# A change to a kernel

A Trainium2 kernel in raw Bass. Each change is traced through the code before it is run; then its result is given, and at the end why.

## The kernel

This version passes the check below. Parts that the changes do not touch are left out, as marked.

~~~python
from contextlib import ExitStack
import itertools
import math
import numpy as np
import concourse.bass as bass
from concourse import mybir
ALU = mybir.AluOpType
ACT = mybir.ActivationFunctionType
AX = mybir.AxisListType
F32 = mybir.dt.float32
F32R = mybir.dt.float32r
BF16 = mybir.dt.bfloat16
I32 = mybir.dt.int32
U8 = mybir.dt.uint8
P = 128
S = 64
B2 = 2
H = 16
DH = P // H
RING = 4
EPS = 1e-5
MASKED = -(2.0 ** 100)
APART = -(2.0 ** 120)
IN_RANGE = "at most four places of 384 columns, added up from products of 0 or 1 with 0, 384, 768 and 1152"
def wait(eng, sem, n, last=None):
    if isinstance(n, int):
        if last is not None:
            n = min(n, last)
        if n <= 0:
            return
    eng.wait_ge(sem, n)
def run_steps(eng, count, depth, ring, step):
    for i in range(count + depth):
        step(i, i % ring)
def rel_bucket(rp, buckets=32, max_distance=128):
    nb = buckets // 2
    out = (rp > 0).astype(np.int32) * nb
    rp = np.abs(rp)
    exact = nb // 2
    large = exact + (np.log(np.maximum(rp, 1).astype(np.float32) / np.float32(exact))
                     / np.float32(math.log(max_distance / exact)) * np.float32(nb - exact)).astype(np.int32)
    return out + np.where(rp < exact, rp, np.minimum(large, nb - 1))
class Core:
    pass
def allocate(c, nc, ctx, NT):
    c.nc, c.NT = nc, NT
    c.sb = lambda name, shape, dt=F32: ctx.enter_context(nc.sbuf_tensor(name, shape, dt))
    c.x = c.sb("x_all", [P, NT, P])
    c.stats = c.sb("ln_stats", [P, NT, 6])
    c.rstd = c.sb("ln_rstd", [P, NT])
    c.nmr = c.sb("ln_neg_mean_rstd", [P, NT])
    c.ln_tmp = c.sb("ln_tmp", [P, 3, NT])
    c.ident = c.sb("ident", [P, P])
    c.ident_bf = c.sb("ident_bf", [P, P], BF16)
    c.head_of_row = c.sb("head_of_row", [P, 4])
    c.batch_of_row = c.sb("batch_of_row", [P, P], BF16)
def load_x(c, x_dram, parts, sems, rel=None, first=None):
    NT = c.NT
    CH = 8
    NQ = NT // CH
    first = first or NQ
    with ExitStack() as ctx:
        block = ctx.enter_context(c.nc.Block())
        landed = c.landed = [sems(f"x_landed{q}") for q in range(NQ)]
        stats_made, weights_landed, made = sems("x_stats_made"), sems("weights_landed"), sems("const_made")
        if rel:
            table = ctx.enter_context(c.nc.sbuf_tensor("rel_table", [H, 32], F32))
            line = ctx.enter_context(c.nc.sbuf_tensor("rel_line", [H, 2 * S], F32))
            flip = ctx.enter_context(c.nc.sbuf_tensor("rel_flip_f32", [P, P], F32))
            loaded, lined, written, flipped = (sems("rel_" + n) for n in ("loaded", "lined", "written", "flipped"))
            buckets = [int(v) for v in rel_bucket(np.arange(2 * S - 1) - (S - 1))] + [0]
            runs = [(v, len(list(same))) for v, same in itertools.groupby(buckets)]
        def chunk(eng, q):
            eng.dma_start(c.x[:, q * CH:(q + 1) * CH, :],
                          x_dram[q * CH * P:(q + 1) * CH * P, :].rearrange("(t p) d -> p t d", p=P)
                          ).then_inc(landed[q], 16)
        @block.sync
# ... lines 78 to 83 stand in the diff
                act.dma_start(table[:, :], rel["dram"]).then_inc(loaded, 16)
            for dst, src in parts:
                act.dma_start(dst, src).then_inc(weights_landed, 16)
            for q in range(NQ - 2, NQ):
                chunk(act, q)
            if parts:
                act.wait_ge(weights_landed, 16 * len(parts))
        @block.gpsimd
        def _(pool):
            run = chain(pool, made)
            run(pool.memset(c.ident[:, :], 0.0))
            run(pool.affine_select(out=c.ident[:, :], in_=c.ident[:, :], compare_op=ALU.not_equal, fill=1.0,
                                   base=0, pattern=[[-1, P]], channel_multiplier=1))
            run(pool.tensor_copy(c.ident_bf[:, :], c.ident[:, :]))
            run(pool.memset(c.head_of_row[:, :], 1.0))
            run(pool.memset(c.batch_of_row[:, :], 1.0))
            for g in range(4):
                part = c.head_of_row[32 * g:32 * g + 32, :]
                run(pool.affine_select(out=part, in_=part, compare_op=ALU.is_ge, fill=0.0,
                                       base=0, pattern=[[-8, 4]], channel_multiplier=1))
                run(pool.affine_select(out=part, in_=part, compare_op=ALU.is_ge, fill=0.0,
                                       base=7, pattern=[[8, 4]], channel_multiplier=-1))
            for g in range(4):
                part = c.batch_of_row[32 * g:32 * g + 32, :]
                run(pool.affine_select(out=part, in_=part, compare_op=ALU.is_ge, fill=0.0,
                                       base=0, pattern=[[1, P]], channel_multiplier=-S))
                run(pool.affine_select(out=part, in_=part, compare_op=ALU.is_ge, fill=0.0,
                                       base=S - 1, pattern=[[-1, P]], channel_multiplier=S))
            if rel:
                run = chain(pool, flipped)
                run(pool.memset(flip[:, :], 0.0))
                for total in (S - 1, S - 1 + S, S - 1 + P):
# ... lines 116 to 126 stand in the diff
                dve.wait_ge(loaded, 16)
                at = 0
                for bucket, n in runs:
                    dve.tensor_copy(line[:, at:at + n], table[:, bucket:bucket + 1].broadcast_to([H, n])
                                    ).then_inc(lined, 1)
                    at += n
            for q in range(first):
                dve.wait_ge(landed[q], 16)
                for t in range(q * CH, (q + 1) * CH):
                    dve.bn_stats(c.stats[:, t, :], c.x[:, t, :]).then_inc(stats_made, 1)
            dve.wait_ge(stats_made, first * CH)
def spread_relative(sp, rel, spread):
    for b in range(B2):
        sp.dma_start(rel["bias"][S * b:S * b + S, :, :],
                     bass.AP(rel["scratch"].tensor, 0, [[1, S], [2 * S, H], [1, S]])).then_inc(spread, 16)
def split_relative(pool, rel, spread, made):
    bias, high, parts = rel["bias"], rel["high"], rel["parts"]
    pool.wait_ge(spread, 16 * B2)
    pool.tensor_copy(parts[0:S, :, :], bias[0:S, :, :]).then_inc(made, 1)
    pool.tensor_copy(high[S:P, :, :], bias[S:P, :, :]).then_inc(made, 1)
    pool.wait_ge(made, 2)
    pool.tensor_tensor(parts[S:P, :, :], bias[S:P, :, :], high[S:P, :, :], ALU.subtract).then_inc(made, 1)
    pool.wait_ge(made, 3)
class Scales:
    def __init__(self, c, name, sems, den=None, times=None, tiles=None):
        self.tiles = slice(0, tiles or c.NT)
        self.c, self.den, self.times = c, den, times
        self.step, self.var_made, self.root_made = sems(name + "_ln"), sems(name + "_var"), sems(name + "_root")
        self.made = sems(name + "_scales")
        self.eps_made = None if den is None else sems(name + "_eps")
        self.times_made = None if times is None else sems(name + "_times")
    def vector(self, dve):
        c, st, step = self.c, self.c.stats[:, self.tiles, :], self.step
        rstd, nmr = c.rstd[:, self.tiles], c.nmr[:, self.tiles]
        mean_e, m2_e, mean_o, m2_o = st[:, :, 1], st[:, :, 2], st[:, :, 4], st[:, :, 5]
        mean, diff, var = (c.ln_tmp[:, j, self.tiles] for j in range(3))
        dve.tensor_tensor(diff, mean_e, mean_o, ALU.subtract).then_inc(step, 1)
        dve.tensor_tensor(var, m2_e, m2_o, ALU.add).then_inc(step, 1)
        dve.wait_ge(step, 1)
        dve.scalar_tensor_tensor(out=diff, in0=diff, scalar=P / 4.0, in1=diff,
                                 op0=ALU.mult, op1=ALU.mult).then_inc(step, 1)
        dve.tensor_tensor(mean, mean_e, mean_o, ALU.add).then_inc(step, 1)
        dve.wait_ge(step, 3)
        dve.tensor_tensor(var, var, diff, ALU.add).then_inc(step, 1)
        if self.den is None:
            dve.wait_ge(step, 5)
            dve.tensor_scalar(var, var, 1.0 / P, EPS, ALU.mult, ALU.add).then_inc(self.var_made, 1)
        else:
            dve.scalar_tensor_tensor(out=rstd, in0=self.den, scalar=EPS, in1=self.den,
                                     op0=ALU.mult, op1=ALU.mult).then_inc(self.eps_made, 1)
            dve.wait_ge(step, 5)
            dve.wait_ge(self.eps_made, 1)
            dve.scalar_tensor_tensor(out=var, in0=var, scalar=1.0 / P, in1=rstd, op0=ALU.mult,
                                     op1=ALU.add).then_inc(self.var_made, 1)
            dve.wait_ge(self.var_made, 1)
        dve.wait_ge(self.root_made, 1)
        dve.reciprocal(rstd, diff).then_inc(step, 1)
        dve.wait_ge(step, 6)
        dve.scalar_tensor_tensor(out=nmr, in0=mean, scalar=-0.5, in1=rstd,
                                 op0=ALU.mult, op1=ALU.mult).then_inc(self.made, 1)
    def scalar(self, act):
        c = self.c
        if self.times is not None:
            dst, src, factor = self.times
            act.activation(dst, src, ACT.Copy, scale=factor).then_inc(self.times_made, 1)
        act.wait_ge(self.var_made, 1)
        act.activation(c.ln_tmp[:, 1, self.tiles], c.ln_tmp[:, 2, self.tiles], ACT.Sqrt).then_inc(self.root_made, 1)
    def ready(self, eng, u, times=False):
        if isinstance(u, int) and u == 0:
            eng.wait_ge(self.made, 1)
            if self.times is not None and times:
                eng.wait_ge(self.times_made, 1)
def layernorm_scales(c, name, sems, den=None):
    with ExitStack() as ctx:
        block = ctx.enter_context(c.nc.Block())
        scales = Scales(c, name, sems, den)
        @block.vector
        def _(dve):
            scales.vector(dve)
            dve.wait_ge(scales.made, 1)
# ... lines 207 to 209 left out
def attention(c, name, sems, w, mask=None, key_mask=False, rel=None, scale=1.0, ctxT=None, q_bias=None, k_bias=None,
              v_bias_col=None, out_bias=None, moe=None, out=None, late=(), times=None, ready=None, gates=None,
              split=None):
    nc, NT = c.nc, c.NT
    DEPTH = 8
    masked = mask is not None
    with ExitStack() as ctx:
        sb = lambda n, shape, dt=F32: ctx.enter_context(nc.sbuf_tensor(f"{name}_{n}", shape, dt))
# ... lines 218 to 231 left out
        less = sb("less_max", [P, 2, H, S])
        PT = sb("probs_T", [P, 2, 8, P])
        Vb = sb("Vblk", [P, RING, B2, 8, 2, DH + 1])
        mx = sb("mx", [P, RING, H])
        rden = sb("rden", [P, RING, H])
# ... lines 237 to 280 left out
        def _(sp):
# ... lines 282 to 307 left out
            if not moe:
                run_steps(sp, NT, DEPTH, RING, step)
                if ready:
                    sp.wait_ge(c.written, 16)
# ... lines 312 to 377 left out
        def _(pe):
# ... lines 379 to 384 left out
            def step(i, r):
# ... lines 386 to 406 left out
                for u, s in at(i, r, 4):
                    if not masked:
                        wait(pe, less_made, u)
                    if rel is not None:
                        for g in range(4):
                            pe.matmul(psS[:, g, 0:256], rel["flip"][:, :],
                                      rel["parts"][:, 4 * g:4 * g + 4, :].rearrange("p h k -> p (h k)"),
                                      start=True, stop=True, skip_group_check=True)
                    if masked:
                        for g in range(4):
                            rows = slice(32 * g, 32 * g + 32)
                            if key_mask:
                                pe.matmul(psS[:, g, 0:256], c.batch_of_row[rows, :],
                                          Mb[rows, s, 0, :].unsqueeze(1).broadcast_to([32, 4, S]),
                                          start=rel is None, stop=True, skip_group_check=True)
# ... lines 422 to 489 left out
        def _(act):
            if scales:
                scales.scalar(act)
            def step(i, r):
# ... lines 494 to 520 left out
                for u, s in at(i, r, 7):
                    wait(act, oT_done, u + 1)
                    wait(act, y_done, u - 3)
                    if moe:
                        for b in range(B2):
                            last = act.activation(oT[:, s, S * b:S * b + S], psO[:, ON + S * b:ON + S * b + S],
                                                  ACT.Identity, bias=moe["v_bias"][:, bass.ds(B2 * u + b, 1)])
                        last.then_inc(oT_kept, 1)
                    elif v_bias_col is not None:
                        act.activation(oT[:, s, :], psO[:, ON:ON + P], ACT.Identity, bias=v_bias_col
# ... lines 531 to 543 left out
                for u, s in at(i, r, 2):
# ... lines 545 to 548 left out
                    if moe:
                        for b in range(B2):
                            cols = slice(S * b, S * b + S)
                            act.activation(qd[:, s, cols], psQKV[:, cols], ACT.Identity, scale=scale,
                                           bias=moe["q_bias"][:, bass.ds(B2 * u + b, 1)])
                            last = act.activation(kd[:, s, cols], psQKV[:, P + S * b:P + S * b + S], ACT.Identity,
                                                  bias=moe["k_bias"][:, bass.ds(B2 * u + b, 1)])
                        last.then_inc(qk_kept, 1)
                    elif q_bias is not None:
                        scales.ready(act, u, True)
                        act.activation(qd[:, s, :], psQKV[:, 0:P], ACT.Identity, scale=scale, bias=q_bias)
                        act.activation(kd[:, s, :], psQKV[:, P:2 * P], ACT.Identity, bias=k_bias).then_inc(qk_kept, 1)
# ... lines 561 to 571 left out
                for u, s in at(i, r, 0) if moe else ():
                    wait(act, xT_done, u - 3)
                    act.activation(xhat[:, s, :], c.x[:, u, :], ACT.Identity, bias=c.nmr[:, bass.ds(u, 1)],
# ... lines 575 to 577 left out
        def _(dve):
            if scales:
                scales.vector(dve)
            def step(i, r):
# ... lines 582 to 602 left out
                if moe:
                    for u, s in at(i, r, 1):
                        wait(dve, wa_made, u + 1)
                        for b in range(B2):
                            last = dve.scalar_tensor_tensor(
# ... lines 608 to 611 left out
                for u, s in at(i, r, 6):
# ... lines 613 to 617 left out
                    dve.tensor_tensor(On[:, s, :].rearrange("p (h d) -> p h d", d=DH), Ov[:, :, 0:DH],
                                      rden[:, s, :].unsqueeze(2).broadcast_to([P, H, DH]), ALU.mult
# ... lines 620 to 660 left out
def linear_attention(c, name, sems, w, mask, scale, ctxT, q_bias, k_bias, v_bias, out_bias, times):
    nc, NT = c.nc, c.NT
    DEPTH = 8
    FILL = 1e-9
    with ExitStack() as ctx:
        sb = lambda n, shape, dt=F32: ctx.enter_context(nc.sbuf_tensor(f"{name}_{n}", shape, dt))
# ... lines 667 to 674 left out
        W = sb("weights", [P, RING, H, S])
# ... lines 676 to 778 left out
        def _(act):
            scales.scalar(act)
            def step(i, r):
# ... lines 782 to 785 left out
                for u, s in at(i, r, 0):
                    wait(act, xT_done, u - 3)
                    scales.ready(act, u)
                    act.activation(xhat[:, s, :], c.x[:, u, :], ACT.Identity, bias=c.nmr[:, bass.ds(u, 1)],
                                   scale=c.rstd[:, bass.ds(u, 1)]).then_inc(xhat_made, 1)
                for u, s in at(i, r, 2):
# ... lines 792 to 795 left out
                    act.activation(flat[:, s, :], psTQK[:, Q:Q + P], ACT.Identity, scale=scale, bias=q_bias)
                    act.activation(still[:, s, :], psTQK[:, K:K + P], ACT.Identity, bias=k_bias).then_inc(qk_kept, 1)
# ... lines 798 to 834 left out
def prepare_relu(c, name, sems, w1, w2, ob, gate, gd):
    nc = c.nc
    with ExitStack() as ctx:
        diff = ctx.enter_context(nc.sbuf_tensor(name + "_diff", [P, 1], F32))
# ... lines 839 to 862 left out
def products(pe, out, whi, wlo, xhi, xlo, first=True, last=True):
    pe.matmul(out, whi, xlo, start=first, stop=False, skip_group_check=True)
# ... lines 865 to 868 left out
class Front:
    def __init__(self, c, name, ctx, sems, extra=0):
        nc = c.nc
        self.c = c
        self.xhat = ctx.enter_context(nc.sbuf_tensor(name + "_xhat", [P, 2, GT, P + extra], F32))
        self.xh = ctx.enter_context(nc.sbuf_tensor(name + "_xh", [P, 2, N4], F32R))
        self.xl = ctx.enter_context(nc.sbuf_tensor(name + "_xl", [P, 2, N4], F32R))
# ... lines 876 to 885 left out
    def scalar_norm(self, act, u, s):
        wait(act, self.xT_done, u - 1)
        for k in range(GT):
            t = u * GT + k
            last = act.activation(self.xhat[:, s, k, :], self.c.x[:, t, :], ACT.Identity,
                                  bias=self.c.nmr[:, bass.ds(t, 1)], scale=self.c.rstd[:, bass.ds(t, 1)])
# ... lines 892 to 920 left out
def gate_logits(c, name, sems, gate, bias, E, r):
    nc, NT, NG = c.nc, c.NT, c.NT // GT
    with ExitStack() as ctx:
        xT = ctx.enter_context(nc.sbuf_tensor(name + "_xT", [P, 2, N4], F32))
        wide = ctx.enter_context(nc.sbuf_tensor(name + "_wide", [P, WIDE], F32))
        rowsT = ctx.enter_context(nc.sbuf_tensor(name + "_rowsT", [P, 2, P], F32))
# ... lines 927 to 929 left out
        staged = ctx.enter_context(nc.sbuf_tensor(name + "_staged", [P, r.shared_w.shape[1]], F32))
# ... lines 931 to 951 left out
        def _(act):
            for u in range(NG):
# ... lines 954 to 956 left out
                for k in range(GT - 1):
                    t = u * GT + k
                    act.activation(r.xhat[:, t, 0:P], c.x[:, t, :], ACT.Identity, bias=c.nmr[:, t:t + 1],
# ... lines 960 to 981 left out
        def _(dve):
# ... lines 983 to 996 left out
            dve.tensor_tensor(c.logits[:, :, 0:E],
                              psL[:, :, :].rearrange("p u (k e) -> p (u k) e", e=WIDE)[:, :, 0:E],
                              bias.unsqueeze(1).broadcast_to([P, NT, E]), ALU.add).then_inc(l_kept, 1)
# ... lines 1000 to 1008 left out
def chosen_gates(c, name, sems, k, gate, bias, expert_w, expert_b, rel, E=8, THRESHOLD=0.1):
    nc, NT, NG = c.nc, c.NT, c.NT // GT
# ... lines 1011 to 1013 left out
    with ExitStack() as ctx:
        sb = lambda n, shape, dt=F32: ctx.enter_context(nc.sbuf_tensor(f"{name}_{n}", shape, dt))
# ... lines 1016 to 1040 left out
        def _(sp):
# ... lines 1042 to 1046 left out
            if rel:
                spread_relative(sp, rel, spread)
            sp.wait_ge(b_landed, 16 * CG * GT)
        @block.gpsimd
        def _(pool):
# ... lines 1052 to 1062 left out
            if rel:
                split_relative(pool, rel, spread, rel_made)
        @block.scalar
        def _(act):
            scales.scalar(act)
            for i in range(STEPS):
                for u, s in group(i, 0):
                    wait(act, turned, (u - 1) * GT)
                    scales.ready(act, u)
                    for j in range(GT // 2):
                        t = u * GT + j
                        act.activation(xhat[:, s, j, :], c.x[:, t, :], ACT.Identity, bias=c.nmr[:, t:t + 1],
# ... lines 1075 to 1119 left out
        def _(dve):
            scales.vector(dve)
            run = chain(dve, gates)
            for i in range(STEPS):
# ... lines 1124 to 1136 left out
                for q in chunk(i, CG + 3):
                    L, R = logits(q), red[:, q % 2, :]
                    wait(dve, l_done, (q + 1) * CG)
                    dve.tensor_tensor(L, psL[:, q, :].rearrange("p (t e) -> p t e", e=WIDE)[:, :, 0:E],
                                      bias.unsqueeze(1).broadcast_to([P, CT, E]), ALU.add).then_inc(added, 1)
# ... lines 1142 to 1162 left out
def soft_moe(c, name, sems, k, later, E=8, HALF=4):
    nc, NT = c.nc, c.NT
    NP, CT = NT // 2, P // E
    with ExitStack() as ctx:
# ... lines 1167 to 1170 left out
        parts = ctx.enter_context(nc.sbuf_tensor(name + "_parts", [P, 4, HALF, P], F32))
        total = ctx.enter_context(nc.sbuf_tensor(name + "_total", [P, 2, 2, P], F32))
# ... lines 1173 to 1257 left out
def routed_relu(c, name, sems, gd, w1, b1, w2, out_bias, sorted_x=None, HC=4):
    nc, NT, NG = c.nc, c.NT, c.NT // GT
    UNITS = 3 * HC
    with ExitStack() as ctx:
        f = Front(c, name, ctx, sems)
        sb = lambda n, shape, dt=F32: ctx.enter_context(nc.sbuf_tensor(f"{name}_{n}", shape, dt))
# ... lines 1264 to 1269 left out
        psD, psH, psY, psO = pb("D", [P, N4]), pb("H", [P, 2, N4]), pb("Y", [P, 2, N4]), pb("O", [P, N4])
# ... lines 1271 to 1288 left out
        def _(pe):
            def second(u, s, q):
# ... lines 1291 to 1293 left out
                mm = products(pe, psY[:, s, :], w2[0][:, q, :], w2[1][:, q, :], hh[:, q % 3, :], hl[:, q % 3, :],
                              first=q == 0, last=q == UNITS - 1)
# ... lines 1296 to 1330 left out
        def _(act):
            def step(i, r):
                for q in range(UNITS):
                    for u, s in at(i, r, 1):
# ... lines 1335 to 1338 left out
                        act.activation(h[:, q % 3, :], psH[:, q % 2, :], ACT.Relu, bias=b1[:, q:q + 1]
                                       ).then_inc(h_kept, 1)
                    for u, s in at(i, r, 2):
                        if q == 2:
                            wait(act, used, u * UNITS + UNITS)
                            wait(act, o_done, u - 1)
                            act.activation(ysb[:, s, :], psY[:, s, :], ACT.Identity, bias=out_bias).then_inc(y_kept, 1)
                    for u, s in at(i, r, 0):
                        if q == 0:
                            wait(act, f.xT_done, u - 1)
                        for k in ((0,), (1, 2), (), (3,))[q] if q < 4 else ():
                            t = u * GT + k
                            last = act.activation(f.xhat[:, s, k, :], c.x[:, t, :], ACT.Identity,
                                                  bias=c.nmr[:, bass.ds(t, 1)], scale=c.rstd[:, bass.ds(t, 1)])
# ... lines 1353 to 1380 left out
        def _(dve):
            def step(i, r):
                for q in range(UNITS):
# ... lines 1384 to 1404 left out
                    for u, s in at(i, r, 1):
                        for at_q, dst, src in ((0, eh, f.xh), (1, el, f.xl)):
                            if q == at_q:
                                last = dve.scalar_tensor_tensor(out=dst[:, s, 0, :], in0=psD[:, :], scalar=0.0,
# ... lines 1409 to 1423 left out
def clear_sorted(sp, sorted_x, zero, spare, cleared, PARTS=4):
# ... lines 1425 to 1431 left out
def route_tokens(c, name, sems, r, E):
    nc, NT = c.nc, c.NT
    NR = r.groups
    MOST = -(-NT * P // N4)
    with ExitStack() as ctx:
        sb = lambda n, shape, dt=F32: ctx.enter_context(nc.sbuf_tensor(f"{name}_{n}", shape, dt))
# ... lines 1438 to 1440 left out
        first = sb("first", [P, E])
        hot, hot_bf = sb("hot", [P, NT, E]), sb("hot_bf", [P, NT, E], BF16)
        before, one = sb("before", [P, P], BF16), sb("one", [P, P], BF16)
# ... lines 1444 to 1457 left out
        def _(pool):
            run = chain(pool, const)
            for e in range(E):
                run(pool.memset(first[:, e:e + 1], float(E - e)))
            run(pool.memset(one[:, :], 1.0))
            run(pool.memset(before[:, :], 1.0))
            run(pool.affine_select(out=before[:, :], in_=before[:, :], compare_op=ALU.is_gt, fill=0.0,
                                   base=0, pattern=[[1, P]], channel_multiplier=-1))
            run(pool.memset(going_on[:, :, :], 1.0))
            run(pool.memset(going_on[:, :, 0:1], 0.0))
            for m in range(MOST):
                run(pool.memset(steps_of_n[:, m:m + 1], float(m * N4)))
            run(pool.memset(ones[:, :], 1.0))
            run(pool.memset(r.start[:, 0:1], 0.0))
            for g in range(NR):
                run(pool.memset(r.group_no[:, g:g + 1], float(g)))
        @block.scalar
        def _(act):
            act.wait_ge(clipped, 1)
            act.activation(L, L, ACT.Sigmoid).then_inc(sig, 1)
        @block.tensor
        def _(pe):
            pe.wait_ge(const, SQUARES)
            pe.matmul(psI[:, 0:2], before[:, :], one[:, 0:2], start=True, stop=True)
            pe.wait_ge(hot_made, 1)
            rhs = hot_bf[:, :, :].rearrange("p t e -> p (t e)")
            pe.matmul(psW[:, :], before[:, :], rhs, start=True, stop=True)
            pe.matmul(psC[:, :], one[:, :], rhs, start=True, stop=True).then_inc(counted, 1)
        @block.vector
        def _(dve):
            run = chain(dve, step)
            dve.tensor_scalar(L, L, -50.0, 50.0, ALU.max, ALU.min).then_inc(clipped, 1)
            dve.wait_ge(sig, 1)
            run(dve.tensor_reduce(r.top[:, :], L, AX.X, ALU.max))
            dve.wait_ge(const, RANKS)
            run(dve.tensor_tensor(L, L, r.top[:, :].unsqueeze(2).broadcast_to([P, NT, E]), ALU.is_equal))
            run(dve.tensor_tensor(L, L, first[:, :].unsqueeze(1).broadcast_to([P, NT, E]), ALU.mult))
            run(dve.tensor_reduce(red[:, :], L, AX.X, ALU.max))
            run(dve.tensor_tensor(hot[:, :, :], L, R, ALU.is_equal))
            dve.tensor_copy(hot_bf[:, :, :], hot[:, :, :]).then_inc(hot_made, 1)
            dve.wait_ge(counted, 1)
            dve.tensor_copy(r.own[:, :], psI[:, 0:1]).then_inc(own_kept, 1)
            dve.wait_ge(const, RUNS)
            run(dve.tensor_copy(counts[:, 1].rearrange("p (e t) -> p e t", t=NT),
                                psC[:, :].rearrange("p (t e) -> p e t", e=E)))
            run(dve.tensor_tensor_scan(counts[:, 0], going_on[:, :, :].rearrange("p e t -> p (e t)"), counts[:, 1],
                                       0.0, ALU.mult, ALU.add))
            up_to = counts[:, 0].rearrange("p (e t) -> p t e", t=NT)
            mine = counts[:, 1].rearrange("p (t e) -> p t e", e=E)
            dve.wait_ge(const, CONSTS)
            run(dve.tensor_tensor(over[:, :, :], up_to[:, NT - 1, :].unsqueeze(2).broadcast_to([P, E, MOST]),
                                  steps_of_n[:, :].unsqueeze(1).broadcast_to([P, E, MOST]), ALU.is_gt))
            run(dve.tensor_reduce(need[:, :], over[:, :, :], AX.X, ALU.add))
            dve.wait_ge(const, STARTS)
            run(dve.tensor_tensor_scan(r.start[:, 1:E + 1], ones[:, :], need[:, :], 0.0, ALU.mult, ALU.add))
            run(dve.tensor_tensor(mine, up_to, psC[:, :].rearrange("p (t e) -> p t e", e=E), ALU.subtract))
            run(dve.tensor_tensor(mine, mine, psW[:, :].rearrange("p (t e) -> p t e", e=E), ALU.add))
            run(dve.tensor_scalar(rows[:, :], r.start[:, :], float(N4), None, ALU.mult))
            run(dve.tensor_tensor(mine, mine, rows[:, 0:E].unsqueeze(1).broadcast_to([P, NT, E]), ALU.add))
            run(dve.tensor_tensor(mine, mine, hot[:, :, :], ALU.mult))
            run(dve.tensor_reduce(red[:, :], mine, AX.X, ALU.add))
            run(dve.tensor_copy(r.place[:, :], red[:, :]))
            dve.wait_ge(own_kept, 1)
def route_rest(dve, r, row0, past, step, own_rows_made, E):
    run = chain(dve, step)
    NR = r.groups
    run(dve.tensor_scalar(r.w_routed[:, :], r.top[:, :], 1e-8, 1.0 - 1e-8, ALU.max, ALU.min))
    run(dve.tensor_tensor(past[:, :, :], r.group_no[:, :].unsqueeze(2).broadcast_to([P, NR, E - 1]),
                          r.start[:, 1:E].unsqueeze(1).broadcast_to([P, NR, E - 1]), ALU.is_ge))
    run(dve.tensor_scalar(r.w_shared[:, :], r.w_routed[:, :], 0.5, 1e-8, ALU.add, ALU.add))
    run(dve.tensor_reduce(row0[:, :], past[:, :, :], AX.X, ALU.add))
    run(dve.tensor_scalar(r.w_shared[:, :], r.w_shared[:, :], 0.5, 2.0, ALU.max, ALU.min))
    run(dve.tensor_scalar(row0[:, :], row0[:, :], float(P), r.own[:, 0:1], ALU.mult, ALU.add))
    run(dve.reciprocal(r.w_shared[:, :], r.w_shared[:, :]))
    dve.tensor_copy(r.weight_row[:, :], row0[:, :]).then_inc(own_rows_made, 1)
    run(dve.tensor_tensor(r.w_routed[:, :], r.w_routed[:, :], r.w_shared[:, :], ALU.mult))
    run(dve.tensor_scalar(r.w_shared[:, :], r.w_shared[:, :], 0.5, None, ALU.mult))
def load_tokens(sp, r, n):
    T = r.tiles_loaded
    sp.dma_start(r.xhat[:, n * T:(n + 1) * T, 0:P],
                 r.token_y[n * T * P:(n + 1) * T * P, :].rearrange("(t p) d -> p t d", p=P)
                 ).then_inc(r.y_loaded[n], 16)
def swiglu(c, name, sems, r, IP, E):
    nc, NT = c.nc, c.NT
# ... lines 1542 to 1549 stand in the diff
        pb = lambda n, shape: ctx.enter_context(nc.psum_tensor(f"{name}_{n}", shape, F32))
        sem = lambda n: sems(f"{name}_{n}")
        w = sb("w", [P, WR, 2, 3 * IP], F32R)
        act_sb, h = sb("act", [P, IC, N4]), sb("h", [P, IC, N4])
        hh, hl = sb("hh", [P, IC, N4], F32R), sb("hl", [P, IC, N4], F32R)
        yT = r.yT
        y_out, token = r.y_out, sb("token", [P, TR, GT], I32)
        psA, psG, psY, psO = pb("A", [P, 2, N4]), pb("G", [P, 2, N4]), pb("Y", [P, 2, N4]), pb("O", [P, N4])
        a_done, a_kept, h_made = sem("a_done"), sem("a_kept"), sem("h_made")
        hh_made, hl_made, used = sem("hh_made"), sem("hl_made"), sem("used")
        y_kept, o_done, o_kept = sem("y_kept"), sem("o_done"), sem("o_kept")
        w_loaded = [sem(f"w_loaded{q}") for q in range(WR)]
        x_loaded, y_stored = ([sem(f"{n}{q}") for q in range(2)] for n in ("x_loaded", "y_stored"))
        token_made, scattered = sem("token_made"), sem("scattered")
        row0, past = sb("row0", [P, r.groups]), sb("past", [P, r.groups, E - 1])
        rest, rows_made = sem("rest"), sem("rows_made")
        block = ctx.enter_context(nc.Block())
        at = steps_of(NG)
        def routed(u):
            return S0 <= u < S0 + r.groups
        def own_at(i, r_, lag):
            for u, s in at(i, r_, lag):
                if routed(u):
                    yield u - S0, u, s
        def shared_at(i, r_, lag):
            for u, s in at(i, r_, lag):
                if not routed(u):
                    yield own_tiles(u), u, s
        def own_tiles(u):
            return u if u < S0 else u - r.groups
        def before(i, r_, q):
            for u, s in at(i, r_, 2 if q else 3):
                yield u, s, (q - 1) % IC
        def weights(u, s):
            z = (u - S0) % WR
            return (w[:, z, 0], w[:, z, 1]) if routed(u) else (r.shared_hi[:, 0], r.shared_lo[:, 0])
        def run_all(eng, step):
            assert S0 % 2 == 0 and r.groups % 2 == 0
            for i in range(NG + 6):
                step(i, i % 2)
        @block.sync
        def _(sp):
            def step(i, r_):
                for g, u, s in own_at(i, r_, 0):
                    if g == 0:
                        sp.wait_ge(scattered, 16 * NT)
                    wait(sp, f.xT_done, u - 1)
                    wait(sp, token_made, g - 1)
                    sp.dma_start(f.xhat[:, s], r.sorted_x[g * N4:(g + 1) * N4, :].rearrange("(t p) d -> p t d", p=P)
                                 ).then_inc(x_loaded[s], 16)
            run_all(sp, step)
            for q in range(2):
                sp.wait_ge(y_stored[q], 16 * GT * (r.groups // 2))
            for n in range(r.tokens_ready):
                load_tokens(sp, r, n)
        @block.gpsimd
        def _(pool):
            def scatter(t):
                pool.indirect_dma_start(r.sorted_x, bass.IndirectOffsetOnAxis(ap=r.place[:, t:t + 1], axis=0),
                                        r.xhat[:, t, :], None).then_inc(scattered, 16)
            def give_back(u, s, g, k):
                pool.indirect_dma_start(r.token_y, bass.IndirectOffsetOnAxis(ap=token[:, g % TR, k:k + 1], axis=0),
                                        y_out[:, s, k, :], None).then_inc(y_stored[s], 16)
            for t in range(EARLY):
                scatter(t)
# ... lines 1615 to 1622 stand in the diff
                        if q == 0:
                            wait(pool, o_kept, u + 1)
                            pool.wait_ge(token_made, g + 1)
                        for k in ((0, 1), (2,), (3,))[q]:
                            give_back(u, s, g, k)
                    if q == 1:
                        for g, u, s in own_at(i, r_, 0):
                            if g == 0:
                                pool.wait_ge(rows_made, 1)
                            if g >= WR:
                                pool.wait_ge(used, (u - WR + 1) * IC)
                            pool.indirect_dma_start(w[:, g % WR, :, :].rearrange("p h n -> p (h n)").bitcast(F32), None,
                                                    r.expert_w,
                                                    bass.IndirectOffsetOnAxis(ap=r.weight_row[:, g:g + 1], axis=0)
                                                    ).then_inc(w_loaded[g % WR], 16)
            run_all(pool, step)
        @block.tensor
        def _(pe):
            def step(i, r_):
                for q in range(IC):
                    for u, s in at(i, r_, 2):
                        n, z = u * IC + q, (s + q) % 2
                        wu_h, wu_l = weights(u, s)
                        if q == 0:
                            if routed(u):
                                pe.wait_ge(w_loaded[(u - S0) % WR], 16 * ((u - S0) // WR + 1))
                            wait(pe, f.lo_made, u + 1)
                        wait(pe, a_kept, n - 1)
                        wait(pe, h_made, n - 1)
                        for ps, o in ((psA, 0), (psG, IP)):
                            cols = slice(o + q * P, o + q * P + P)
                            mm = products(pe, ps[:, z, :], wu_h[:, cols], wu_l[:, cols], f.xh[:, s, :], f.xl[:, s, :])
                        mm.then_inc(a_done, 1)
                    for u, s in at(i, r_, 3):
                        wu_h, wu_l = weights(u, s)
                        if q == 0:
                            wait(pe, y_kept, u - 1)
                        wait(pe, hl_made, u * IC + q + 1)
                        cols = slice(2 * IP + q * P, 2 * IP + q * P + P)
                        products(pe, psY[:, s, :], wu_h[:, cols], wu_l[:, cols], hh[:, q, :], hl[:, q, :],
                                 first=q == 0, last=q == IC - 1).then_inc(used, 1)
                    if q == 1:
                        for u, s in at(i, r_, 1):
                            if routed(u):
                                pe.wait_ge(x_loaded[s], (u - S0 - s) * 8 + 16)
                            wait(pe, f.lo_made, u)
                            for k in range(GT):
                                src = f.xhat[:, s, k, 0:P] if routed(u) else r.xhat[:, own_tiles(u) * GT + k, 0:P]
                                mm = pe.transpose(f.psT[:, P * k:P * k + P], src, c.ident[:, :])
                            mm.then_inc(f.xT_done, 1)
                        for u, s in at(i, r_, 4):
                            wait(pe, y_kept, u + 1)
                            wait(pe, o_kept, u)
                            for k in range(GT):
                                mm = pe.transpose(psO[:, P * k:P * k + P], yT[:, s, P * k:P * k + P], c.ident[:, :])
                            mm.then_inc(o_done, 1)
            run_all(pe, step)
        @block.scalar
        def _(act):
            def step(i, r_):
                for q in range(IC):
                    for u, s in at(i, r_, 2):
                        n, z = u * IC + q, (s + q) % 2
                        wait(act, a_done, n + 1)
                        wait(act, h_made, n - IC + 1)
                        act.activation(act_sb[:, q, :], psA[:, z, :], ACT.Silu).then_inc(a_kept, 1)
                    for u, s, p in before(i, r_, q):
                        n = u * IC + p
                        wait(act, h_made, n + 1)
                        wait(act, used, n - IC + 1)
                        act.activation(hh[:, p, :], h[:, p, :], ACT.Copy).then_inc(hh_made, 1)
                    if q == 0:
                        for u, s in at(i, r_, 4):
                            wait(act, used, u * IC + IC)
                            wait(act, o_done, u - 1)
                            act.activation(yT[:, s, :], psY[:, s, :], ACT.Copy).then_inc(y_kept, 1)
                    if q == 1:
                        for u, s in at(i, r_, 1):
                            wait(act, a_done, (u - 1) * IC)
                            f.scalar_hi(act, u, s)
            run_all(act, step)
        @block.vector
        def _(dve):
            def step(i, r_):
                for q in range(IC):
# ... lines 1708 to 1717 left out
                    if q == 1:
                        for g, u, s in own_at(i, r_, 1):
                            dve.wait_ge(x_loaded[s], (g - s) * 8 + 16)
                            if g >= TR:
                                dve.wait_ge(y_stored[s], 16 * GT * ((g - s - TR) // 2 + 1))
                            dve.tensor_copy(token[:, g % TR, :], f.xhat[:, s, :, P].bitcast(I32)
# ... lines 1724 to 1731 left out
                for m, u, s in shared_at(i, r_, 4):
                    wait(dve, o_done, u + 1)
                    for k in range(GT):
                        t = m * GT + k
                        last = dve.scalar_tensor_tensor(out=c.x[:, t, :], in0=psO[:, P * k:P * k + P],
# ... lines 1737 to 1796 left out
def gather_attention(c, name, sems, r, ctx_dram, ctxT, mask, gamma, beta, scale):
    nc, NT = c.nc, c.NT
# ... lines 1799 to 1804 left out
    with ExitStack() as octx:
        o_all = octx.enter_context(nc.sbuf_tensor(name + "_o_all", [P, NT, P + 1], F32))
        with ExitStack() as ctx:
            sb = lambda n, shape, dt=F32: ctx.enter_context(nc.sbuf_tensor(f"{name}_{n}", shape, dt))
# ... lines 1809 to 1942 left out
            def _(act):
                for i in range(NT + 40):
                    for u, s in at(i, 15):
                        wait(act, max_made, u + 1)
                        wait(act, pT_done, u - 3)
                        act.activation(pr[:, s, :], psS[:, u % 2, 0:P], ACT.Exp, bias=less[:, s:s + 1]
# ... lines 1949 to 1960 left out
                    for u, s in at(i, 11):
                        wait(act, scales_made, u // GR + 1)
                        wait(act, xT_done, u - 3)
                        act.activation(xhat[:, s, :], c.x[:, u, :], ACT.Identity, bias=c.nmr[:, u:u + 1],
                                       scale=c.rstd[:, u:u + 1]).then_inc(xhat_made, 1)
                    for u, late in behind_o(i, 39):
# ... lines 1967 to 1972 left out
                        act.activation(o_all[:, u, 0:P], o_all[:, u, 0:P], ACT.Identity, bias=o_nmr[:, u:u + 1],
# ... lines 1974 to 2083 left out
def mixture_gates(c, name, sems, wg1, bg1, wg2, bg2, bias_w, moe, scale, E=4, TOP_K=2):
    nc, NT = c.nc, c.NT
    NB = B2 * NT
    with ExitStack() as ctx:
        sb = lambda n, shape, dt=F32: ctx.enter_context(nc.sbuf_tensor(f"{name}_{n}", shape, dt))
# ... lines 2089 to 2097 left out
        at, last, first = sb("at", [NB, E]), sb("last", [NB, 1]), sb("first", [NB, 1])
# ... lines 2099 to 2110 left out
        def _(dve):
# ... lines 2112 to 2133 left out
            run(dve.tensor_reduce(first[:, :], at[:, :], AX.X, ALU.add))
            dve.tensor_tensor(first[:, :], first[:, :], last[:, :], ALU.subtract).then_inc(at_made, 1)
# ... lines 2136 to 2142 left out
            for j, where in enumerate((first, last)):
# ... lines 2144 to 2158 left out
        def _(pe):
# ... lines 2160 to 2175 left out
            for j, where in enumerate((first, last)):
# ... lines 2177 to 2192 left out
        def _(act):
# ... lines 2194 to 2199 left out
            act.activation(hidden[:, :], psH[:, 0:NB], ACT.Relu, bias=bg1).then_inc(act_done, 1)
            act.wait_ge(exp_in, 1)
            act.activation(lg[:, :], lg[:, :], ACT.Exp).then_inc(act_done, 1)
def store_x(c, out, sems):
    NT = c.NT
    with ExitStack() as ctx:
# ... lines 2206 to 2208 left out
        def _(sp):
            CH = 8
# ... lines 2211 to 2218 left out
def program(nc, a, out, NT, stages):
    with ExitStack() as outer:
# ... lines 2221 to 2232 left out
        def stage(name):
            ctx = ExitStack()
            parts = []
            def sb(n, shape, dt=F32):
                return ctx.enter_context(nc.sbuf_tensor(f"{name}_w_{n}", shape, dt))
# ... lines 2238 to 2267 left out
        if "L1a" in stages:
            sb, take, parts = early("L1a")
            w = projections(take, "L1_xattn_W{}")
            rel = {"flip": sb("flip", [P, P], F32R), "parts": sb("rel_parts", [P, H, S], F32R),
                   "bias": sb("rel_bias", [P, H, S]), "high": sb("rel_high", [P, H, S], F32R),
                   "dram": a["L1_xattn_rel_bias"],
                   "scratch": nc.dram_tensor("rel_scratch", [H, 2 * S], F32, kind="Internal").ap()}
            L1a_set = (w, rel)
        if "L1f" in stages:
# ... lines 2277 to 2280 left out
            for e, (up, bias, down) in enumerate((
# ... lines 2282 to 2286 left out
                for q in range(HC):
                    parts.append((b1[:, e * HC + q:e * HC + q + 1], column(bias[q * P:q * P + P])))
# ... lines 2289 to 2354 left out
        if "L1a" in stages:
            free_semaphores()
            w, rel = L1a_set
            if "L0f" not in stages:
                with ExitStack() as pctx:
# ... lines 2360 to 2362 left out
                    def _(sp):
                        spread_relative(sp, rel, spread)
                    @block.gpsimd
                    def _(pool):
                        split_relative(pool, rel, spread, rel_made)
            attention(c, "L1a", sems, w, mask=a["mask1"], key_mask=True, rel=rel, ctxT=a["ctx_T"],
# ... lines 2369 to 2387 left out
        if "L2f" in stages:
            ctx, sb, take, parts = stage("L2f")
            with ctx:
# ... lines 2391 to 2407 left out
                r.yT = L1a_set[1]["bias"][:, :, :].rearrange("p (s h) k -> p s (h k)", s=2)
                r.y_out = L1f_set[0][:, 0:2 * N4].rearrange("p (s t n) -> p s t n", s=2, t=GT)
                if "L1f" not in stages:
                    with ExitStack() as zctx:
                        zero = zctx.enter_context(nc.sbuf_tensor("L2f_zero", [P, P], F32))
                        spare = zctx.enter_context(nc.sbuf_tensor("L2f_spare", [P, sorted_x.shape[0] // P, 1], I32))
# ... lines 2414 to 2449 left out
def layout(inp):
# ... lines 2451 to 2466 left out
    I = inp["L2_ffn_sw1"].shape[0]
    IC = -(-I // P)
# ... lines 2469 to 2488 left out
~~~

## The check

Each version is built for the chip and then run in the instruction-level simulator with its race detector on. The run must end, and the outputs must be finite and agree with the reference within bounds. A version can fail by a data race, a semaphore race, a deadlock, NaN or inf, wrong values, a read of memory that it has not written, or a refusal by the build. The simulator fills memory that was never written with NaN and refuses most reads of bytes that still belong to an earlier tile.

## Change 1, to the kernel above

~~~diff
--- before.py
+++ after.py
@@ -78,6 +78,12 @@
         def _(sp):
             for q in range(NQ - 2):
                 chunk(sp, q)
+            if rel:
+                sp.wait_ge(lined, len(runs))
+                sp.dma_start(rel["scratch"], line[:, :]).then_inc(written, 16)
+                c.written = written
+                if first == NQ:
+                    sp.wait_ge(written, 16)
         @block.scalar
         def _(act):
             if rel:
@@ -116,11 +122,6 @@
                     run(pool.affine_select(out=flip[:, :], in_=flip[:, :], compare_op=ALU.not_equal, fill=1.0,
                                            base=-total, pattern=[[1, P]], channel_multiplier=1))
                 run(pool.tensor_copy(rel["flip"][:, :], flip[:, :]))
-                pool.wait_ge(lined, len(runs))
-                pool.dma_start(rel["scratch"], line[:, :]).then_inc(written, 16)
-                c.written = written
-                if first == NQ:
-                    pool.wait_ge(written, 16)
         @block.vector
         def _(dve):
             if rel:
@@ -1542,8 +1543,8 @@
     NS = NT // GT
     NG = NS + r.groups
     IC = IP // P
-    WR, TR, EARLY, PACE = 4, 8, 8, 5
-    S0 = NS - 2
+    WR, TR, EARLY, PACE = 4, 8, 8, 6
+    S0 = NS - 4
     with ExitStack() as ctx:
         f = Front(c, name, ctx, sems, 1)
         sb = lambda n, shape, dt=F32: ctx.enter_context(nc.sbuf_tensor(f"{name}_{n}", shape, dt))
@@ -1615,8 +1616,8 @@
             def step(i, r_):
                 for q in range(IC):
                     for m, u, s in shared_at(i, r_, 2):
-                        first = EARLY + u * PACE + (0, 2, 4)[q]
-                        for t in range(first, min(first + (2, 2, 1)[q], NT)):
+                        first = EARLY + u * PACE + 2 * q
+                        for t in range(first, min(first + 2, NT)):
                             wait(pool, a_done, u * IC + q + 1)
                             scatter(t)
                     for g, u, s in own_at(i, r_, 5):
~~~

### Trace

1. Hunks, in order.
 - `load_x`, sync: gains a wait on `lined`, the DMA of `line` to `rel["scratch"]` (increments `written`), the binding of `c.written`, and a conditional wait.
 - `load_x`, gpsimd: loses those same lines.
 - `swiglu`, constants: `PACE` goes from 5 to 6 and `S0` from `NS - 2` to `NS - 4`. `S0` feeds `routed`, `own_tiles`, `weights`, and the `x_loaded` and `w_loaded` counts.
 - `swiglu`, gpsimd: the scatter of tile t now goes two per q, gated by `a_done`. It touches `r.sorted_x` and `scattered`.

2. Relative line, now on SP. Could SP wait for `lined` while something needed for `lined` sits behind it? The increments come from `dve.tensor_copy(line...)`, issued after `dve.wait_ge(loaded, 16)`. `loaded` comes from `act.dma_start(table...)`, which stands first in the act block. Neither follows the SP wait: SP issues its chunks 0..NQ-3 before it, and the last two are on act. `lined` gets one increment per run and the wait asks for `len(runs)`, which is all of them. A plain F32 DMA from SBUF to DRAM is legal from SP. This closes without a cycle.

3. `c.written` is bound while the sync function is traced, which lies in `load_x`, before any later stage. The visible consumer is `sp.wait_ge(c.written, 16)` in `attention`. The moved DMA still adds 16 once. When `first < NQ`, the block can close with the DMA still reading `line`. The removed lines had the same conditional wait, and whether a later tensor reuses those bytes is decided in lines left out. Nothing printed shows a new fault; the last conditional wait closes the `first == NQ` case.

4. Constants. `run_all` asserts `S0 % 2 == 0`. Taking 2 more from an even `S0` keeps it even, and slot parity stays too. `own_tiles(u)` gives u below `S0` and `u - r.groups` above, so the shared tiles still cover 0..NS-1.

5. What is IC? The old tuples `(0, 2, 4)[q]` and `(2, 2, 1)[q]`, and `((0, 1), (2,), (3,))[q]`, have three entries, and all must be visited or tiles and rows would be skipped. So IC = 3. With N4 = 512 = GT * P, GT is 4.

6. Does the scatter still cover every tile before the routed units? The units that scatter are shared ones. Those after the routed block have large u and start past NT, so only u = 0..S0-1 help. Coverage is 8 + 6(NS-4), and it must reach NT = 4·NS, which needs NS ≥ 8. NT itself is not printed. The old pace would give 8 + 5(NS-4), which at NS = 8 is 28 of 32, while the new one gives exactly 32. That exact fit points to NT = 32, NS = 8, S0 = 4. `mixture_gates` puts 2·NT rows on partitions, which bounds NT by 64.

7. Scatters with NT = 32.
 - Before the loop: t = 0..7.
 - u = 0: first = 8, so q = 0, 1, 2 give 8-9, 10-11, 12-13.
 - u = 1: 14..19.
 - u = 2: 20..25.
 - u = 3: q = 0 gives 26-27, q = 1 gives 28-29, q = 2 gives 30-31.
 No tile is missed. The last pair waits `wait(pool, a_done, u * IC + q + 1)`, that is a_done ≥ 3·3 + 2 + 1 = 12.

8. Question: is the twelfth `a_done` produced before anything demands the full scatter? SP at i = 4 has u = 4, g = 0 and runs `sp.wait_ge(scattered, 16 * NT)`, i.e. 512. Only after that is the first `x_loaded[0]` load issued. So `x_loaded[0]` reaches 16 only after t = 30 and 31 have landed.

9. PE at step i = 5, in program order.
 - q = 0: `at(i, r_, 2)` is u = 3, n = 9, and the matmuls bring `a_done` to 10. Lag 3 handles u = 2.
 - q = 1: u = 3, n = 10, `a_done` reaches 11. Lag 3 again. Then `if q == 1: for u, s in at(i, r_, 1)` gives u = 4, which is routed because S0 = 4. So `pe.wait_ge(x_loaded[0], (4 - 4 - 0) * 8 + 16)` waits for 16.
 - q = 2: u = 3, n = 11, would bring `a_done` to 12. It stands behind that wait on the same queue.

 So PE waits for `x_loaded[0]`, which waits on SP for `scattered` = 512, which waits on Pool for `a_done` ≥ 12, which PE gives only after its wait. The cycle is closed. The Trainium skill's tensor engine page says PE pulls only LDWEIGHTS ahead while MATMULs stay in program order, so the q = 2 matmuls cannot run early.

10. Test against the old values, to see that the trace is not too strict. With S0 = 6 and PACE = 5, u = 4 begins at 28: q = 0 gives 28-29 and q = 1 gives 30-31, needing a_done ≥ 14. The first routed wait on PE is at i = 7, q = 1, after u = 5, q = 1 (a_done 17). No cycle there, which agrees with the passing version.

11. Could other sizes escape? At NS = 16, S0 = 12 and tiles 62-63 go out at u = 9, q = 0, well before PE waits at i = 13; no cycle. At NS = 4, S0 = 0, only 8 tiles are ever scattered, so SP waits for ever. NS = 8 is the size the new pace is cut for, and it hangs.

12. Remaining places. Pool at i = 4, q = 1 waits for `rows_made`, and the first gathers need no `used` because g < WR. The later `used` wait, (u - 4 + 1)·3, keeps its relation to u. `x_loaded` and `y_stored` counts use g and s only. No second fault is seen.

13. Weighing. The moved DMA closes. The scatter of the last two tiles waits for the third product of unit S0-1, while PE stops for the first routed tile after the second product of that same unit. This is certain on every schedule at NT = 32. The only doubt is NT, inferred from the constants. The forecast is a hang in `swiglu`, before any wrong value could be compared.

Verdict before the run: it deadlocks (chance of passing: 9 in 100).

### Result

The version failed with a data race.

~~~text
RaceCondition: Single-core race (core 0)
WRITE(L0a_xhat) without proper synchronization with prior op READ(rel_line) that updates rel_written to 16, but this WRITE only waited on rel_written >= 0. The prior op is SDMA packets on HWDGE queue of SP (qSPDynamicHW) engines 0,1,2,3,4,5,6,7,8,9,10,11,12,13,14,15 (#6 on engine 0).
Prior Instruction I-59 :  SP DMACopy wait:S[rel_lined]>=28 out=[dt.float32@rel_scratch_set:[[128, 16], [1, 128]]] in=[dt.float32@rel_line_set:[[128, 16], [1, 128]]] queue=qSPDynamicHW mode=Copy oob_is_err=True cce_op=AluOpType.bypass single_packet=False ant_dge_precooked=True  update:S[rel_written]+=16
Current Instruction I-660 :  PL TensorScalarPtr wait:S[L0a_scales]>=1 out=[dt.float32@L0a_xhat_set:[[512, 128], [1, 128]]] in=[dt.float32@x_all_set:[[8192, 128], [1, 128]], dt.float32@ln_rstd_set:[[64, 128], [1, 1]], dt.float32@ln_neg_mean_rstd_set:[[64, 128], [1, 1]]] op0=AluOpType.mult reverse0=False op1=AluOpType.add reverse1=False apply_transpose=False is_tensor_scalar_addr=False is_scalar_tensor_tensor=False is_tensor_tensor_scan=False negate_second_output=False  update:S[L0a_xhat_made]++1
~~~

## Trying a fix

The message sets the earlier op, I-59, SP's DMA reading `rel_line` (it waited for `rel_lined` >= 28), against I-660, Pool's write of `L0a_xhat`, which waited only for `L0a_scales` >= 1 and has seen `rel_written` >= 0. `line` belongs to the ExitStack of `load_x`, so its bytes return when the block closes and `L0a_xhat` takes them. The change moved the DMA from Pool to SP. The kept `if first == NQ:` skips the wait in this run, likely because the caller passes a smaller `first`; nothing then joins SP's DMA to the block's end. A repair can see all 16 increments of `written` before `line` is given up. SP's own wait at that place covers every later owner. The moved DMA stays. No other printed line has this slip.

~~~diff
--- before.py
+++ after.py
@@ -83,6 +83,5 @@
                 sp.dma_start(rel["scratch"], line[:, :]).then_inc(written, 16)
                 c.written = written
-                if first == NQ:
-                    sp.wait_ge(written, 16)
+                sp.wait_ge(written, 16)
         @block.scalar
         def _(act):
~~~

SP now leaves the block only after `line` has been read, so later owners of its bytes come after it. `lined` needs only `loaded` and DVE copies, so no cycle arises. The `x_all` row of 8192 gives NT = 64 and S0 = 12; tiles 62 and 63 scatter at u = 9, without deadlock. The remaining risk is `load_tokens`: four shared units now follow the routed ones, and the last may still read `r.xhat` when SP overwrites it. Chance of passing: 74 in 100.

The patched version passed the check.

The run confirms that SP's unconditional wait on `written` clears the race and that no deadlock follows. The `load_tokens` race that the forecast feared was not reported. It was not run on a chip. The patch cures the fault and keeps the whole change; it gives up letting the block of `load_x` close while the DMA runs. Allocating `line` in a scope that outlives the DMA would keep that. The new `PACE` and `S0` were not tested alone.

## Why change 1 failed

The deciding rule, from the Trainium skill's DMA page, is that the full completion semaphore shows a DMA finished, and that the issuing engine or queue is no substitute for a wait on it. The kernel before the change had the same conditional wait, but issued the DMA from Pool, the engine that later writes the reused bytes. What protected it is not printed: it may have been that shared engine, as the check counts it, or a drain of Pool's DMAs at the block's end. By the rule above, issuing the DMA from Pool does not by itself show that its read is done when Pool later writes the bytes. A chip has no order here either: a late read would put normalised activations into the bias. How often it loses was not run.

The trace in hindsight. Step 3 stood at the fault and closed it: "The removed lines had the same conditional wait" and "Nothing printed shows a new fault". It treated an unchanged wait as unchanged protection, although the issuing engine had changed, and closed only the `first == NQ` case. Step 13 repeats the error with "The moved DMA closes". The `ExitStack` in `load_x` and the bare `first < NQ` path were printed; the overlapping `L0a_xhat` allocation and its Pool writer were not.

Step 6 guessed NT = 32 because 8 + 6·4 = 32 fitted exactly, and steps 7 to 10, the close of step 11 ("NS = 8 is the size the new pace is cut for"), the "i = 4" of step 12 and step 13 rest on that. The message shows `x_all_set:[[8192, 128], ...]`, so NT = 8192 / 128 = 64, NS = 16 and S0 = 12. Tiles 62 and 63 go out at u = 9, q = 0, as step 11 itself computed: no cycle. The patched version keeps `PACE` 6 and `S0 = NS - 4` and passed, so it has no such deadlock. Step 6's 28 of 32 pairs the old pace with the new `S0`; the kernel before the change, with `S0` of 6 at NS = 8, covers 8 + 5·6 = 38, so that contrast says nothing about NT.

To carry over. When a DMA that reads a scoped buffer moves to another engine's queue, find what orders its last read before the first reuse of those bytes after the scope ends, as a wait on its full completion count does; an unchanged conditional wait is not evidence. A hang that depends on an unprinted size should not be treated as certain because one size fits neatly.
